# Feed-forward stage: run-time skip of the weights' low-part matmuls, and ScalarE writing the rounded activations of the second and third layers directly

A Trainium2 kernel in raw Bass, reviewed for correctness before it was run.

## The reference

~~~python
import numpy as np
import jax
import jax.numpy as jnp
def _softmax(x, axis=-1):
    return jax.nn.softmax(x, axis=axis)
def _gelu(x):
    return jax.nn.gelu(x, approximate=True)
def _silu(x):
    return jax.nn.silu(x)
def _sigmoid(x):
    return jax.nn.sigmoid(x)
def _layernorm(x, axis=-1, eps=1e-05):
    m = jnp.mean(x, axis=axis, keepdims=True)
    v = jnp.var(x, axis=axis, keepdims=True)
    return (x - m) / jnp.sqrt(v + eps)
def _scatter_add(tgt, idx, src, axis=0):
    return tgt.at[idx].add(src)
def _segment_sum(src, seg, n):
    return jax.ops.segment_sum(src, seg, n)
kernel_name = 'mk_sandwich_d1_jaxref_r8_26acef'
def setup_inputs(seed: int=0):
    np.random.seed(seed)
    _w = jnp.asarray
    def _L0_attn_setup():
        import jax, jax.numpy as jnp
        import numpy as np
        B, S, E, H, P = (2, 256, 128, 16, 256)
        HD = E // H
        key = jax.random.key(seed)
        ks = jax.random.split(key, 10)
        std = E ** (-0.5)
        x = jax.random.normal(ks[0], (B, S, E), jnp.float32)
        Wq = jax.random.normal(ks[1], (E, E), jnp.float32) * std
        Wk = jax.random.normal(ks[2], (E, E), jnp.float32) * std
        Wv = jax.random.normal(ks[3], (E, E), jnp.float32) * std
        Wo = jax.random.normal(ks[4], (E, E), jnp.float32) * std
        rel_key = jax.random.normal(ks[5], (P, HD), jnp.float32) * 0.02
        z = jnp.zeros((E,), jnp.float32)
        return {'x': x, 'Wq': Wq, 'bq': z, 'Wk': Wk, 'bk': z, 'Wv': Wv, 'bv': z, 'Wo': Wo, 'bo': z, 'rel_key': rel_key}
    _L0_attn_in = _L0_attn_setup()
    def _L0_ffn_setup():
        import jax, jax.numpy as jnp
        import numpy as np
        D_IN, D_HID = (128, 512)
        def _ternary(key, shape):
            return jax.random.randint(key, shape, -1, 2).astype(jnp.float32)
        def _tlin(x, w, s):
            return jnp.einsum('bsi,oi->bso', x, w) * s
        key = jax.random.key(seed)
        ks = jax.random.split(key, 12)
        inv = lambda fan: 1.0 / np.sqrt(fan).astype(np.float32)
        return {'x': jax.random.normal(ks[0], (4, 256, D_IN), dtype=jnp.float32), 'w1_w': _ternary(ks[1], (D_HID, D_IN)), 'w1_s': jax.random.uniform(ks[2], (D_HID,), dtype=jnp.float32) * inv(D_IN), 'w2_w': _ternary(ks[3], (D_HID, D_IN)), 'w2_s': jax.random.uniform(ks[4], (D_HID,), dtype=jnp.float32) * inv(D_IN), 'h1_w': _ternary(ks[5], (D_HID, D_HID)), 'h1_s': jax.random.uniform(ks[6], (D_HID,), dtype=jnp.float32) * inv(D_HID), 'h2_w': _ternary(ks[7], (D_HID, D_HID)), 'h2_s': jax.random.uniform(ks[8], (D_HID,), dtype=jnp.float32) * inv(D_HID), 'w3_w': _ternary(ks[9], (D_IN, D_HID)), 'w3_s': jax.random.uniform(ks[10], (D_IN,), dtype=jnp.float32) * inv(D_HID)}
    _L0_ffn_in = _L0_ffn_setup()
    _d = {'L0_attn_x': _L0_attn_in['x'], 'L0_attn_Wq': _L0_attn_in['Wq'], 'L0_attn_bq': _L0_attn_in['bq'], 'L0_attn_Wk': _L0_attn_in['Wk'], 'L0_attn_bk': _L0_attn_in['bk'], 'L0_attn_Wv': _L0_attn_in['Wv'], 'L0_attn_bv': _L0_attn_in['bv'], 'L0_attn_Wo': _L0_attn_in['Wo'], 'L0_attn_bo': _L0_attn_in['bo'], 'L0_attn_rel_key': _L0_attn_in['rel_key'], 'L0_ffn_w1_w': _L0_ffn_in['w1_w'], 'L0_ffn_w1_s': _L0_ffn_in['w1_s'], 'L0_ffn_w2_w': _L0_ffn_in['w2_w'], 'L0_ffn_w2_s': _L0_ffn_in['w2_s'], 'L0_ffn_h1_w': _L0_ffn_in['h1_w'], 'L0_ffn_h1_s': _L0_ffn_in['h1_s'], 'L0_ffn_h2_w': _L0_ffn_in['h2_w'], 'L0_ffn_h2_s': _L0_ffn_in['h2_s'], 'L0_ffn_w3_w': _L0_ffn_in['w3_w'], 'L0_ffn_w3_s': _L0_ffn_in['w3_s']}
    _x0 = _d['L0_attn_x']
    _d['L0_attn_x'] = jax.random.normal(jax.random.fold_in(jax.random.key(seed), 1), (4, 1024, 128), dtype=_x0.dtype)
    del _x0
    return _d
def reference(L0_attn_x, L0_attn_Wq, L0_attn_bq, L0_attn_Wk, L0_attn_bk, L0_attn_Wv, L0_attn_bv, L0_attn_Wo, L0_attn_bo, L0_attn_rel_key, L0_ffn_w1_w, L0_ffn_w1_s, L0_ffn_w2_w, L0_ffn_w2_s, L0_ffn_h1_w, L0_ffn_h1_s, L0_ffn_h2_w, L0_ffn_h2_s, L0_ffn_w3_w, L0_ffn_w3_s):
    def _L0_attn_ref(x, Wq, bq, Wk, bk, Wv, bv, Wo, bo, rel_key):
        import jax, jax.numpy as jnp
        import numpy as np
        B, S, E, H, P = (2, 256, 128, 16, 256)
        HD = E // H
        b, s, e = x.shape
        p, hd = rel_key.shape
        h = e // hd
        scale = hd ** (-0.5)
        def split_heads(t):
            return t.reshape(b, s, h, hd).transpose(0, 2, 1, 3)
        q = split_heads(x @ Wq + bq)
        k = split_heads(x @ Wk + bk)
        v = split_heads(x @ Wv + bv)
        scores = jnp.einsum('bhid,bhjd->bhij', q, k)
        rel = jnp.einsum('bhid,pd->bhip', q, rel_key)
        i = jnp.arange(s)[:, None]
        j = jnp.arange(s)[None, :]
        rel_idx = jnp.clip(j - i + p - 1, 0, p - 1)
        bias = jnp.take_along_axis(rel, jnp.broadcast_to(rel_idx[None, None], (b, h, s, s)), axis=3)
        causal = j <= i
        logits = jnp.where(causal[None, None], (scores + bias) * scale, -jnp.inf)
        attn = jax.nn.softmax(logits, axis=-1)
        out = jnp.einsum('bhij,bhjd->bhid', attn, v)
        out = out.transpose(0, 2, 1, 3).reshape(b, s, e)
        return out @ Wo + bo
    def _L0_ffn_ref(x, w1_w, w1_s, w2_w, w2_s, h1_w, h1_s, h2_w, h2_s, w3_w, w3_s):
        import jax, jax.numpy as jnp
        import numpy as np
        D_IN, D_HID = (128, 512)
        def _ternary(key, shape):
            return jax.random.randint(key, shape, -1, 2).astype(jnp.float32)
        def _tlin(x, w, s):
            return jnp.einsum('bsi,oi->bso', x, w) * s
        h = jax.nn.silu(_tlin(x, w1_w, w1_s)) * _tlin(x, w2_w, w2_s)
        h = jax.nn.gelu(_tlin(h, h1_w, h1_s), approximate=False)
        h = jax.nn.gelu(_tlin(h, h2_w, h2_s), approximate=False)
        return _tlin(h, w3_w, w3_s)
    x = L0_attn_x
    x = x + _layernorm(_L0_attn_ref(_layernorm(x, axis=-1), L0_attn_Wq, L0_attn_bq, L0_attn_Wk, L0_attn_bk, L0_attn_Wv, L0_attn_bv, L0_attn_Wo, L0_attn_bo, L0_attn_rel_key), axis=-1)
    x = x + _layernorm(_L0_ffn_ref(_layernorm(x, axis=-1), L0_ffn_w1_w, L0_ffn_w1_s, L0_ffn_w2_w, L0_ffn_w2_s, L0_ffn_h1_w, L0_ffn_h1_s, L0_ffn_h2_w, L0_ffn_h2_s, L0_ffn_w3_w, L0_ffn_w3_s), axis=-1)
    return x
_drawn_inputs = setup_inputs
def setup_inputs(seed=0):
    import zlib
    import numpy as np
    out = dict(_drawn_inputs(seed))
    spreads = {'L0_attn_bq': (0.0, 0.1),
     'L0_attn_bk': (0.0, 0.8),
     'L0_attn_bv': (0.0, 0.1),
     'L0_attn_bo': (0.0, 0.1)}
    factors = {'L0_attn_rel_key': 7.261}
    for name, (base, spread) in spreads.items():
        noise = np.random.default_rng([zlib.crc32(name.encode()), seed]).standard_normal(out[name].shape)
        drawn = base * np.exp(spread * noise) if base else spread * noise
        out[name] = jnp.asarray(drawn.astype(out[name].dtype))
    for name, factor in factors.items():
        out[name] = (out[name] * factor).astype(out[name].dtype)
    return out
~~~

## The kernel before

This version passed the check below.

Parts that the change does not touch are left out, as marked.

~~~python
import concourse.bass as bass
from concourse import mybir
from contextlib import ExitStack
F32 = mybir.dt.float32
F32R = mybir.dt.float32r
BF16 = mybir.dt.bfloat16
ALU = mybir.AluOpType
ACT = mybir.ActivationFunctionType
AX = mybir.AxisListType
B, S, E = 4, 1024, 128
HD, H = 8, 16
P = 256
HID = 512
TOK = B * S
BLK = 128
NB = S // BLK
HG = 4
UNITS = B * H // HG
PARTS = 3
ROWS = PARTS * PARTS * HD
KROWS = 96
EPS = 1e-5
SCALE = float(HD) ** -0.5
MASKED = -1.0e30
GROUPS = [(0,), (1, 7), (2, 6), (3, 5), (4,)]
NG = len(GROUPS)
STEPS = NG * HG
RCH = 16
CHUNKS = 2 * BLK // RCH
HALF = CHUNKS // 2
QB = HG * NB
BG = H // HG
UNIT_QK = PARTS * HD * HG * S
KINDS = 3
BIASCOLS = QB * KINDS * BLK
FC = 512
NC = S // FC
NT = FC // 128
NZ = 4
HC = HID // 128
# ... lines 41 to 55 left out
def build(nc, ctx, x, Wq, bq, Wk, bk, Wv, bv, Wo, bo, rel, w1, s1, w2, s2, h1, sh1, h2, sh2, w3, s3, out):
    def sb(name, shape, dt=F32, where=ctx):
        return where.enter_context(nc.sbuf_tensor(name, shape, dt))
    def ps(name, shape, where=ctx):
        return where.enter_context(nc.psum_tensor(name, shape, F32))
    def sem(name):
        return ctx.enter_context(nc.semaphore(name))
    q_dram = nc.dram_tensor("q_dram", [UNITS, PARTS, HD, HG, S], BF16, kind="Internal")
    k_dram = nc.dram_tensor("k_dram", [UNITS, HD, PARTS, HG, S], BF16, kind="Internal")
    m_dram = nc.dram_tensor("m_dram", [UNITS, PARTS, HG, S], BF16, kind="Internal")
    v_dram = nc.dram_tensor("v_dram", [B, BG, 128, NB, HG, 32], F32, kind="Internal")
    g_dram = nc.dram_tensor("g_dram", [HD, PARTS, P], BF16, kind="Internal")
    gx_dram = nc.dram_tensor("gx_dram", [HD, 2], F32, kind="Internal")
# ... lines 69 to 118 left out
    LNS = 5
    PRT = 14
    with nc.Block() as block:
        @block.sync
        def _(sp):
            for dst, src in ((wq_sb[:, :], Wq), (wk_sb[:, :], Wk), (wv_sb[:, :], Wv),
# ... lines 125 to 128 left out
                             (rel_t[:, :], ap(rel.tensor, 0, [[1, HD], [HD, P]]))):
                sp.dma_start(dst, src).then_inc(s_par, 16)
            sp.dma_start(xin[:, :, :], ap(x.tensor, 0, [[E, 128], [128 * E, NB], [1, E]])).then_inc(s_xin, 16)
            sp.wait_ge(s_gs, 8)
            sp.dma_start(g_dram.ap(), rel_p[:, :, :]).then_inc(s_gst, 16)
# ... lines 134 to 141 left out
            def batch(b, first):
                sp.wait_ge(s_xh, b + 1)
                nxt = (b + 1) % B
                sp.dma_start(xin[:, :, :], ap(x.tensor, nxt * (S * E), [[E, 128], [128 * E, NB], [1, E]])).then_inc(s_xin, 16)
                sp.wait_ge(s_vst, b + 1)
                for g in range(BG):
# ... lines 148 to 185 left out
        def _(dve):
            dve.wait_ge(s_par, 8 * 16)
            nc.vector.tensor_tensor(kb_c[:, :], bk_c[:, :], r0_c[:, :], ALU.add).then_inc(s_gs, 1)
            nc.vector.tensor_scalar(rel_s[:, :], rel_t[:, :], rel_t[:, 0:1], None, ALU.subtract).then_inc(s_gs, 1)
            dve.wait_ge(s_gs, 2)
            nc.vector.tensor_reduce(out=gx[:, 0:1], in_=rel_s[:, :], op=ALU.max, axis=AX.X).then_inc(s_gs, 1)
            nc.vector.tensor_reduce(out=gx[:, 1:2], in_=rel_s[:, :], op=ALU.min, axis=AX.X).then_inc(s_gs, 1)
            nc.vector.tensor_copy(rel_p[:, 0, :], rel_s[:, :]).then_inc(s_gs, 1)
            dve.wait_ge(s_gs, 5)
# ... lines 195 to 201 left out
            def batch(b, first):
# ... lines 203 to 214 left out
                ln_wait(2)
                nc.vector.tensor_scalar(var_e[:, :], mv[:, :, 1], EPS, None, ALU.add).then_inc(s_ln, 1)
                dve.wait_ge(s_std, b + 1)
                nc.vector.reciprocal(rstd[:, :], std[:, :]).then_inc(s_ln, 1)
# ... lines 219 to 228 left out
                dve.wait_ge(s_kf, b + 1)
                nc.vector.tensor_reduce(out=k_ext[:, 0:1], in_=kf[:, :], op=ALU.max, axis=AX.X).then_inc(s_part, 1)
                nc.vector.tensor_reduce(out=k_ext[:, 1:2], in_=kf[:, :], op=ALU.min, axis=AX.X).then_inc(s_part, 1)
                dve.wait_ge(s_qf, b + 1)
                nc.vector.tensor_scalar(q_pos[:, :], qf[:, :], 0.0, None, ALU.max).then_inc(s_part, 1)
                nc.vector.tensor_scalar(q_neg[:, :], qf[:, :], 0.0, None, ALU.min).then_inc(s_part, 1)
                part_wait(2)
                nc.vector.tensor_tensor(k_ext[:, :], k_ext[:, :], g_ext[:, :], ALU.add).then_inc(s_part, 1)
# ... lines 237 to 302 left out
        def _(pe):
            pe.wait_ge(s_par, 8 * 16)
            pe.wait_ge(s_pool, 8)
            def batch(b, first):
# ... lines 307 to 328 left out
                for t in range(NB):
                    last = nc.tensor.matmul(p_v[:, t * 128:(t + 1) * 128], xT[:, t * 128:(t + 1) * 128], wv_sb[:, :],
                                            start=True, stop=True)
                last.then_inc(s_v, 1)
                pe.wait_ge(s_part, b * PRT + 6)
                for j in range(2):
                    c = slice(j * 512, (j + 1) * 512)
                    nc.tensor.matmul(p_tr[0:H, c], k_sel[:, 0, :], q_pos[:, c], start=True, stop=False)
                    nc.tensor.matmul(p_tr[0:H, c], k_sel[:, 1, :], q_neg[:, c], start=False, stop=True).then_inc(s_u, 1)
            turns(pe, B, batch)
    pone.close()
# ... lines 340 to 370 left out
    ACT_CH = set(range(HALF, HALF + 4))
    NDVE = CHUNKS - len(ACT_CH)
    def dve_count(c):
        return sum(1 for k in range(c + 1) if k not in ACT_CH)
    def act_count(c):
        return sum(1 for k in range(c + 1) if k in ACT_CH)
    def tile_cols(g):
        col, got = 0, []
        for j in GROUPS[g]:
            got.append((j, col, NB - j))
            col += (NB - j) * BLK
        return got
    def pv_pieces(g):
        got = []
        for j, col, _ in tile_cols(g):
            i = j * BLK
            while i < S:
                end = min(S, (i // 512 + 1) * 512)
                got.append((j, col + i - j * BLK, i, end))
                i = end
        return got
    def bias_q(buf, kind, c):
        r = (c % HALF) * RCH
        return bias[buf][:, 0:BIASCOLS].rearrange("p (q k r) -> p k q r", k=KINDS, r=BLK)[:, kind, :, r:r + RCH]
    with nc.Block() as block:
        @block.sync
        def _(sp):
# ... lines 398 to 408 left out
            for p in range(2):
                load_qk(p, p)
                load_v(p, p)
            with sp.Fori(0, UNITS // 2 - 1) as i:
                for p in range(2):
                    sp.wait_ge(t_s, i * (2 * STEPS) + (p + 1) * STEPS)
# ... lines 415 to 418 left out
        def _(pool):
# ... lines 420 to 432 left out
            for c in range(HALF):
                masks((dve_count(c), c + 1), 0, c)
            with pool.Fori(0, UNITS // 2 - 1) as i:
                for p in range(2):
                    for c in range(HALF):
                        masks((i * (2 * NDVE) + (p + 1) * NDVE + dve_count(c), i * (2 * HALF) + (p + 1) * HALF + c + 1),
                              1 - p, c)
            for c in range(HALF):
                masks(((UNITS - 1) * NDVE + dve_count(c), (UNITS - 1) * HALF + c + 1), 1, c)
        @block.tensor
        def _(pe):
            def scores(T, p, s, first=False):
# ... lines 445 to 448 left out
                for j, col, n in tile_cols(g):
                    i, c = j * BLK, col
                    while i < S:
                        w = min(S - i, 512 - c % 512)
                        last = nc.tensor.matmul(tile[:, c:c + w], k_sb[p][:, h * S + j * BLK:h * S + (j + 1) * BLK],
                                                q_sb[p][:, h * S + i:h * S + i + w], start=True, stop=True)
                        i, c = i + w, c + w
                last.then_inc(t_s, 1)
            def relative(before, p, c, first=False):
# ... lines 458 to 460 left out
                q = q_sb[p][:, :].rearrange("k (q r) -> k r q", r=BLK)
                bank = p_b[c % 2]
                for k in range(RCH):
                    r = (c % HALF) * RCH + k
                    w0 = P - 1 - r if c < HALF else BLK - 1 - r
                    last = nc.tensor.matmul(bank[:, k * QB:(k + 1) * QB], rel_w[:, w0:w0 + BLK], q[:, r, :],
                                            start=True, stop=True)
                last.then_inc(t_bmm, 1)
            def copies(u_dve, u_act, c):
                if c >= 2:
                    return u_dve + dve_count(c - 2), u_act + act_count(c - 2)
                k = CHUNKS - 2 + c
                return u_dve - NDVE + dve_count(k), u_act - len(ACT_CH) + act_count(k)
            def values(need_exp, p, g, piece):
                pieces = pv_pieces(g)
                if piece >= len(pieces):
                    return
                if piece == 0:
                    pe.wait_ge(t_exp, need_exp)
                j, c, i, end = pieces[piece]
                for h in range(HG):
                    last = nc.tensor.matmul(p_o[32 * h:32 * h + 32, i:end], v_sb[p][:, j, h * 32:(h + 1) * 32],
                                            probs[(p + g) % 2][:, h, c:c + end - i],
                                            start=(j == 0), stop=(j == (3 if end <= 512 else 4)))
                if piece == len(pieces) - 1:
                    last.then_inc(t_pv, 1)
            def unit(u, p, last_unit):
                T0 = u * STEPS
                for s in range(HG, STEPS):
# ... lines 490 to 497 left out
                    if not last_unit:
                        c = s - HG
                        if c == 0:
                            pe.wait_ge(t_q[1 - p], 2 * loads_next(u, p))
                        relative(copies((u + 1) * NDVE, (u + 1) * len(ACT_CH), c), 1 - p, c)
                if last_unit:
                    values(T0 + STEPS, p, NG - 1, 0)
# ... lines 505 to 511 left out
                for n in range(NB):
                    last = nc.tensor.transpose(p_o[:, n * BLK:(n + 1) * BLK], o_raw[:, n * BLK:(n + 1) * BLK], ident[:, :])
                last.then_inc(t_otr, 1)
            turn = [None]
            def loads(u, p):
                return turn[0] * 16 + 16
            def loads_next(u, p):
                return turn[0] * 16 + 16 + 16 * p
            pe.wait_ge(t_q[0], 32)
            for c in range(CHUNKS):
                relative(copies(0, 0, c) if c >= 2 else None, 0, c, first=c < 2)
            pe.wait_ge(t_k[0], 16)
            for s in range(HG):
                scores(s, 0, s, first=s < 2)
            turn[0] = 0
            unit(0, 0, False)
            unit(1, 1, False)
            with pe.Fori(1, UNITS // 2 - 1) as i:
                turn[0] = i
                for p in range(2):
                    unit(i * 2 + p, p, False)
            turn[0] = UNITS // 2 - 1
            unit(UNITS - 2, 0, False)
            unit(UNITS - 1, 1, True)
        @block.vector
        def _(dve):
            def add(T, p, s):
                g, h = divmod(s, HG)
                dve.wait_ge(t_s, T + 1)
                for j, col, n in tile_cols(g):
                    nb = min(KINDS, n)
                    start = h * (NB * KINDS * BLK) + j * (KINDS * BLK)
                    term = bias[p][:, start:start + nb * 512].rearrange("p (k x) -> p k x", x=512)[:, :, 0:BLK]
                    cols = p_s[s % 2][:, col:col + nb * BLK].rearrange("p (k x) -> p k x", x=BLK)
                    last = nc.vector.tensor_tensor(cols, cols, term, ALU.add)
                last.then_inc(t_add, 1)
            def copy_bank(n, buf, c):
# ... lines 549 to 551 left out
            def ready(u):
                dve.wait_ge(t_near, u * HALF + HALF)
                dve.wait_ge(t_bev, u * NDVE + NDVE)
                dve.wait_ge(t_beva, u * len(ACT_CH) + len(ACT_CH))
            def unit(u, p, last_unit):
                for s in range(HG, STEPS):
# ... lines 558 to 579 left out
            unit(1, 1, False)
            with dve.Fori(1, UNITS // 2 - 1) as i:
                for p in range(2):
                    unit(i * 2 + p, p, False)
            unit(UNITS - 2, 0, False)
            unit(UNITS - 1, 1, True)
        @block.scalar
        def _(act):
            def exps(u, p, s):
# ... lines 589 to 591 left out
                nc.scalar.activation(probs[(p + g) % 2][:, h, 0:width], p_s[s % 2][:, 0:width], ACT.Exp,
                                     scale=SCALE).then_inc(t_exp, 1)
            def copy_bank(n, buf, c):
                act.wait_ge(t_bmm, n)
# ... lines 596 to 622 left out
            unit(1, 1, False)
            with act.Fori(1, UNITS // 2 - 1) as i:
                for p in range(2):
                    unit(i * 2 + p, p, False)
            unit(UNITS - 2, 0, False)
            unit(UNITS - 1, 1, True)
    ptwo.close()
    two.close()
    stage3(nc, ctx, sb, ps, sem, ident, o_all, x, Wo, bo, w1, s1, w2, s2, h1, sh1, h2, sh2, w3, s3, out)
def stage3(nc, ctx, sb, ps, sem, ident, o_all, x, Wo, bo, w1, s1, w2, s2, h1, sh1, h2, sh2, w3, s3, out):
    wo_sb = sb("wo_sb", [128, 128])
    bo_b = sb("bo_b", [128, NC * NT, 128])
    s1_c, s2_c, sh1_c, sh2_c = (sb(n, [128, HC]) for n in ("s1_c", "s2_c", "sh1_c", "sh2_c"))
    s3_c = sb("s3_c", [128, 1])
    WEIGHTS = [("w1", w1, HC, E), ("w2", w2, HC, E), ("h1", h1, HC, HID), ("h2", h2, HC, HID), ("w3", w3, 1, HID)]
    whi = [sb(f"{n}_hi", [128, cols // 128, rows * 128], F32R) for n, _, rows, cols in WEIGHTS]
    wlo = [sb(f"{n}_lo", [128, cols // 128, rows * 128], F32R) for n, _, rows, cols in WEIGHTS]
    x1_all = sb("x1_all", [128, TOK])
    x1T_hi = sb("x1T_hi", [128, S], F32R)
    x1T_lo = sb("x1T_lo", [128, S], F32R)
    act_f = [sb(f"act_f{k}", [128, HC, FC]) for k in range(NC)]
    xres = sb("xres", [128, NB, 128])
    o_cur = sb("o_cur", [128, NB, 128])
    oT = sb("oT", [128, S])
    y = sb("y", [128, NB, 128])
    zT = sb("zT", [128, S])
    res = sb("res", [128, NB, 128])
    st3, st4 = (sb(n, [128, NB, 6]) for n in ("st3", "st4"))
    mv3, mv4 = (sb(n, [128, NB, 2]) for n in ("mv3", "mv4"))
    ve3, sd3, rs3, nm3, ve4, sd4, rs4 = (sb(n, [128, NB]) for n in ("ve3", "sd3", "rs3", "nm3", "ve4", "sd4", "rs4"))
    nat = ExitStack()
    wnat = [sb(f"{n}_nat", [128, rows, cols], F32, nat) for n, _, rows, cols in WEIGHTS]
    nat.close()
    hid_hi = [[sb(f"hid{k}_{l}_hi", [128, HC, FC], F32R) for l in range(2)] for k in range(NC)]
    hid_lo = [[sb(f"hid{k}_{l}_lo", [128, HC, FC], F32R) for l in range(2)] for k in range(NC)]
    p_z = [ps(f"p_z{k}", [128, FC]) for k in range(NZ)]
    p_pre = [ps(f"p_pre{k}", [128, FC]) for k in range(NC)]
    p_post = [ps(f"p_post{k}", [128, FC]) for k in range(NC)]
    a_alone = sem("a_alone")
    a_small = sem("a_small")
    a_wl = [sem(f"a_wl{n}") for n in range(len(WEIGHTS))]
    a_w = sem("a_w")
    a_whi, a_wlo = sem("a_whi"), sem("a_wlo")
    r_x = sem("r_x")
    r_oc = sem("r_oc")
    r_otr, r_oT = sem("r_otr"), sem("r_oT")
    r_y = sem("r_y")
    r_dv = sem("r_dv")
    r_sd = sem("r_sd")
    r_xtr, r_hi, r_lo = sem("r_xtr"), sem("r_hi"), sem("r_lo")
    f_z = sem("f_z")
    f_act = sem("f_act")
    f_mul = sem("f_mul")
    f_hi, f_lo = sem("f_hi"), sem("f_lo")
    w_zT, w_tr, w_dv, w_sd, w_out = sem("w_zT"), sem("w_tr"), sem("w_dv"), sem("w_sd"), sem("w_out")
    PRE, POST = 15, 6
    ACTS = 3 * HC * NC
    ZT = NC * (2 * HC + 2 * HC + 1)
    TILES = [(0, k, w, o) for k in range(NC) for o in range(HC) for w in range(2)]
    TILES += [(l, k, l + 1, o) for l in (1, 2) for k in range(NC) for o in range(HC)]
    TILES += [(3, k, 4, 0) for k in range(NC)]
    assert len(TILES) == ZT
    def split_of(l, k, o):
        return (l * NC + k) * HC + o
    def reader(idx):
        l, k, w, o = TILES[idx]
        if l == 3:
            return w_zT, NC, k
        if l == 0 and w == 1:
            return f_mul, NC * HC, k * HC + o
        return f_act, ACTS, split_of(l, k, o)
    wbanks = [(w, k, rows) for w, (_, _, rows, cols) in enumerate(WEIGHTS) for k in range(cols // 128)]
    with nc.Block() as block:
        @block.sync
        def _(sp):
            def weight(n):
                sp.dma_start(wnat[n][:, :, :], WEIGHTS[n][1].rearrange("(r p) c -> p r c", p=128)).then_inc(a_wl[n], 16)
            weight(0)
            weight(1)
            for dst, src in [(wo_sb[:, :], Wo), (bo_b[:, :, :], ap(bo.tensor, 0, [[0, 128], [0, NB], [1, 128]])),
                             (s3_c[:, :], s3.rearrange("(p a) -> p a", a=1))] + \
                    [(d[:, :], ap(v.tensor, 0, [[1, 128], [128, HC]]))
                     for d, v in ((s1_c, s1), (s2_c, s2), (sh1_c, sh1), (sh2_c, sh2))]:
                sp.dma_start(dst, src).then_inc(a_small, 16)
            def tokens(n):
                sp.dma_start(xres[:, :, :], ap(x.tensor, n * (S * E), [[E, 128], [128 * E, NB], [1, E]])).then_inc(r_x, 16)
            def store(n):
                sp.wait_ge(w_dv, n * POST + POST)
                sp.dma_start(ap(out.tensor, n * (S * E), [[E, 128], [128 * E, NB], [1, E]]),
                             res[:, :, :]).then_inc(w_out, 16)
            tokens(0)
            for n in range(2, len(WEIGHTS)):
                weight(n)
            sp.wait_ge(r_dv, 9)
            tokens(1)
            def turn(n):
                sp.wait_ge(r_dv, n * PRE + 9)
                tokens(n + 1)
                store(n - 1)
            with sp.Fori(1, B - 1) as n:
                turn(n)
            store(B - 2)
            store(B - 1)
            sp.wait_ge(w_out, 16 * B)
        @block.gpsimd
        def _(pool):
            def gather(n, first):
                if not first:
                    pool.wait_ge(r_otr, n * NC)
                src = o_all[:, bass.ds(n * (NB * 128), NB * 128)].rearrange("p (g n d) -> p n g d", g=BG, n=NB)
                nc.gpsimd.tensor_copy(o_cur[:, :, :].rearrange("p n (g d) -> p n g d", g=BG), src).then_inc(r_oc, 1)
            turns(pool, B, gather)
        @block.tensor
        def _(pe):
            def weight_bank(i):
                w, k, rows = wbanks[i]
                if k == 0:
                    pe.wait_ge(a_wl[w], 16)
                if i >= NZ:
                    pe.wait_ge(a_whi, i - NZ + 1)
                    pe.wait_ge(a_wlo, i - NZ + 1)
                for r in range(rows):
                    last = nc.tensor.transpose(p_z[i % NZ][:, r * 128:(r + 1) * 128],
                                               wnat[w][:, r, k * 128:(k + 1) * 128], ident[:, :])
                last.then_inc(a_w, 1)
            def transposes(dst, src, t0):
                for t in range(NT):
                    last = nc.tensor.transpose(dst[:, t * 128:(t + 1) * 128], src(t0 + t), ident[:, :])
                return last
            def pre_outputs(n, first):
                pe.wait_ge(r_oc, n + 1)
                if not first:
                    pe.wait_ge(r_lo, n * NC)
                for k in range(NC):
                    transposes(p_pre[k], lambda t: o_cur[:, t, :], k * NT).then_inc(r_otr, 1)
            def pre_project(n):
                for k in range(NC):
                    pe.wait_ge(r_oT, n * NC + k + 1)
                    for t in range(NT):
                        c = (k * NT + t) * 128
                        last = nc.tensor.matmul(p_pre[k][:, t * 128:(t + 1) * 128], oT[:, c:c + 128], wo_sb[:, :],
                                                start=True, stop=True)
                    last.then_inc(r_y, 1)
            def pre_hidden(n):
                pe.wait_ge(r_dv, n * PRE + PRE)
                for k in range(NC):
                    transposes(p_pre[k], lambda t: y[:, t, :], k * NT).then_inc(r_xtr, 1)
            def post_transpose(n, first):
                for k in range(NC):
                    pe.wait_ge(w_zT, n * NC + k + 1)
                    if k == 0 and not first:
                        pe.wait_ge(w_dv, n * POST)
                    transposes(p_post[k], lambda t: zT[:, t * 128:(t + 1) * 128], k * NT).then_inc(w_tr, 1)
            def layer(n, l, k, first):
                if l == 0:
                    if k == 0:
                        pe.wait_ge(r_lo, n * NC + NC)
                    hi, lo = [x1T_hi[:, k * FC:(k + 1) * FC]], [x1T_lo[:, k * FC:(k + 1) * FC]]
                else:
                    pe.wait_ge(f_lo, n * ACTS + split_of(l - 1, k, HC - 1) + 1)
                    hi, lo = ([t[k][(l + 1) % 2][:, j, :] for j in range(HC)] for t in (hid_hi, hid_lo))
                for idx, (tl, tk, w, o) in enumerate(TILES):
                    if (tl, tk) != (l, k):
                        continue
                    if idx >= NZ:
                        s, per, place = reader(idx - NZ)
                        pe.wait_ge(s, n * per + place + 1)
                    elif not first:
                        s, per, place = reader(max(i for i in range(ZT) if i % NZ == idx))
                        pe.wait_ge(s, n * per + place + 1 - per)
                    bank = p_z[idx % NZ]
                    cols = slice(o * 128, (o + 1) * 128)
                    for j in range(len(hi)):
                        nc.tensor.matmul(bank[:, :], whi[w][:, j, cols], hi[j], start=(j == 0), stop=False)
                        nc.tensor.matmul(bank[:, :], whi[w][:, j, cols], lo[j], start=False, stop=False)
                        last = nc.tensor.matmul(bank[:, :], wlo[w][:, j, cols], hi[j], start=False,
                                                stop=(j == len(hi) - 1))
                    last.then_inc(f_z, 1)
            pe.wait_ge(a_small, 7 * 16)
            weight_bank(0)
            weight_bank(1)
            pre_outputs(0, True)
            pre_project(0)
            for i in range(2, len(wbanks)):
                weight_bank(i)
            pe.wait_ge(a_wlo, len(wbanks))
            pre_hidden(0)
            def turn(n, first, last):
                if not last:
                    pre_outputs(n + 1, False)
                layer(n, 0, 0, first)
                if not first:
                    post_transpose(n - 1, isinstance(n, int) and n == 1)
                if not last:
                    pre_project(n + 1)
                layer(n, 0, 1, first)
                for l in (1, 2):
                    for k in range(NC):
                        layer(n, l, k, first)
                if not last:
                    pre_hidden(n + 1)
                for k in range(NC):
                    layer(n, 3, k, first)
            turn(0, True, False)
            turn(1, False, False)
            with pe.Fori(2, B - 1) as n:
                turn(n, False, False)
            turn(B - 1, False, True)
            post_transpose(B - 1, False)
        @block.scalar
        def _(act):
            def weight_bank(i):
                w, k, rows = wbanks[i]
                act.wait_ge(a_w, i + 1)
                nc.scalar.activation(whi[w][:, k, :], p_z[i % NZ][:, 0:rows * 128], ACT.Copy).then_inc(a_whi, 1)
            def pre_oT(n, first):
                if not first:
                    act.wait_ge(r_y, n * NC)
                for k in range(NC):
                    act.wait_ge(r_otr, n * NC + k + 1)
                    nc.scalar.activation(oT[:, k * FC:(k + 1) * FC], p_pre[k][:, :], ACT.Copy).then_inc(r_oT, 1)
            def pre_root(n, which):
                act.wait_ge(r_dv, n * PRE + (5, 12)[which])
                nc.scalar.activation(sd3[:, :], ve3[:, :], ACT.Sqrt).then_inc(r_sd, 1)
            def pre_hi(n, first):
                if not first:
                    act.wait_ge(f_z, (n - 1) * ZT + 2 * HC * NC)
                for k in range(NC):
                    act.wait_ge(r_xtr, n * NC + k + 1)
                    nc.scalar.activation(x1T_hi[:, k * FC:(k + 1) * FC], p_pre[k][:, :], ACT.Copy).then_inc(r_hi, 1)
            def activations(n, l, k, first):
                fn, sc = ((ACT.Silu, s1_c), (ACT.Gelu, sh1_c), (ACT.Gelu, sh2_c))[l]
                if l == 0 and not first:
                    act.wait_ge(f_lo, n * ACTS + split_of(2, k, HC - 1) + 1 - ACTS)
                for idx, (tl, tk, w, o) in enumerate(TILES):
                    if (tl, tk) == (l, k) and not (l == 0 and w == 1):
                        act.wait_ge(f_z, n * ZT + idx + 1)
                        nc.scalar.activation(act_f[k][:, o, :], p_z[idx % NZ][:, :], fn,
                                             scale=sc[:, o:o + 1]).then_inc(f_act, 1)
            def outputs(n, first):
                if not first:
                    act.wait_ge(w_tr, n * NC)
                for k in range(NC):
                    idx = ZT - NC + k
                    act.wait_ge(f_z, n * ZT + idx + 1)
                    nc.scalar.activation(zT[:, k * FC:(k + 1) * FC], p_z[idx % NZ][:, :], ACT.Copy,
                                         scale=s3_c[:, 0:1]).then_inc(w_zT, 1)
            def post_root(n):
                act.wait_ge(w_dv, n * POST + 3)
                nc.scalar.activation(sd4[:, :], ve4[:, :], ACT.Sqrt).then_inc(w_sd, 1)
            act.wait_ge(a_small, 7 * 16)
            weight_bank(0)
            weight_bank(1)
            pre_oT(0, True)
            pre_root(0, 0)
            for i in range(2, 6):
                weight_bank(i)
            pre_root(0, 1)
            for i in range(6, len(wbanks)):
                weight_bank(i)
            pre_hi(0, True)
            def turn(n, first, last):
                activations(n, 0, 0, first)
                if not last:
# ... lines 887 to 900 left out
                outputs(n, first)
            turn(0, True, False)
            with act.Fori(1, B - 1) as n:
                turn(n, False, False)
            turn(B - 1, False, True)
            post_root(B - 1)
        @block.vector
        def _(dve):
            def weight_bank(i):
                w, k, rows = wbanks[i]
                dve.wait_ge(a_whi, i + 1)
                nc.vector.tensor_tensor(wlo[w][:, k, :], p_z[i % NZ][:, 0:rows * 128],
                                        whi[w][:, k, :].bitcast(F32), ALU.subtract).then_inc(a_wlo, 1)
            def statistics(st, mv, ve, src, chain, base, k):
                for t in range(NB):
                    last = nc.vector.bn_stats(st[:, t, :], src(t))
                last.then_inc(chain, 1)
                wait_alone(dve, chain, base + k, a_alone)
# ... lines 919 to 921 left out
                dve.wait_ge(chain, base + k + 1)
                nc.vector.tensor_scalar(ve[:, :], mv[:, :, 1], EPS, None, ALU.add).then_inc(chain, 1)
            def pre_step(ins, n, k):
                ins.then_inc(r_dv, 1)
# ... lines 926 to 930 left out
            def x1_rows(n):
                return x1_all[:, bass.ds(n * S, S)].rearrange("p (t e) -> p t e", e=E)
            def pre_y(n, first):
                if not first:
# ... lines 935 to 962 left out
                    nc.vector.tensor_tensor(x1T_lo[:, c], p_pre[k][:, :], x1T_hi[:, c].bitcast(F32),
                                            ALU.subtract).then_inc(r_lo, 1)
            def post_statistics(n):
                for k in range(NC):
                    dve.wait_ge(w_tr, n * NC + k + 1)
                statistics(st4, mv4, ve4, lambda t: p_post[t // NT][:, (t % NT) * 128:(t % NT + 1) * 128],
                           w_dv, n * POST, 1)
            def post_out(n, first):
                dve.wait_ge(w_sd, n + 1)
                nc.vector.reciprocal(rs4[:, :], sd4[:, :]).then_inc(w_dv, 1)
                dve.wait_ge(w_dv, n * POST + 4)
                if not first:
                    dve.wait_ge(w_out, n * 16)
                for t in range(NB):
                    last = nc.vector.tensor_scalar(res[:, t, :], p_post[t // NT][:, (t % NT) * 128:(t % NT + 1) * 128],
                                                   mv4[:, t, 0:1], rs4[:, t:t + 1], ALU.subtract, ALU.mult)
                last.then_inc(w_dv, 1)
                dve.wait_ge(w_dv, n * POST + 5)
                nc.vector.tensor_tensor(res[:, :, :], res[:, :, :], x1_rows(n), ALU.add).then_inc(w_dv, 1)
            def split(n, l, k, o):
                src, place = act_f[k][:, o, :], split_of(l, k, o)
                nc.vector.tensor_copy(hid_hi[k][l % 2][:, o, :], src).then_inc(f_hi, 1)
                dve.wait_ge(f_hi, n * ACTS + place + 1)
                nc.vector.tensor_tensor(hid_lo[k][l % 2][:, o, :], src, hid_hi[k][l % 2][:, o, :].bitcast(F32),
                                        ALU.subtract).then_inc(f_lo, 1)
            def gated(n, k):
                for o in range(HC):
                    idx = TILES.index((0, k, 1, o))
                    dve.wait_ge(f_z, n * ZT + idx + 1)
                    dve.wait_ge(f_act, n * ACTS + split_of(0, k, o) + 1)
                    nc.vector.scalar_tensor_tensor(out=act_f[k][:, o, :], in0=p_z[idx % NZ][:, :],
                                                   scalar=s2_c[:, o:o + 1], in1=act_f[k][:, o, :],
                                                   op0=ALU.mult, op1=ALU.mult).then_inc(f_mul, 1)
                    dve.wait_ge(f_mul, n * (NC * HC) + k * HC + o + 1)
                    split(n, 0, k, o)
            def splits(n, l, k):
                for o in range(HC):
                    dve.wait_ge(f_act, n * ACTS + split_of(l, k, o) + 1)
                    split(n, l, k, o)
            dve.wait_ge(a_small, 7 * 16)
            weight_bank(0)
            weight_bank(1)
            pre_y(0, True)
            pre_x1(0)
            for i in range(2, 6):
                weight_bank(i)
            pre_xh(0)
            for i in range(6, len(wbanks)):
                weight_bank(i)
            pre_lo(0)
            def turn(n, first, last):
                gated(n, 0)
                if not last:
                    pre_y(n + 1, False)
                gated(n, 1)
                if not first:
                    post_statistics(n - 1)
                splits(n, 1, 0)
                if not last:
                    pre_x1(n + 1)
                if not first:
                    post_out(n - 1, isinstance(n, int) and n == 1)
                splits(n, 1, 1)
                splits(n, 2, 0)
                if not last:
                    pre_xh(n + 1)
                splits(n, 2, 1)
                if not last:
                    pre_lo(n + 1)
            turn(0, True, False)
            turn(1, False, False)
            with dve.Fori(2, B - 1) as n:
                turn(n, False, False)
            turn(B - 1, False, True)
            post_statistics(B - 1)
            post_out(B - 1, False)
_INS = ['L0_attn_x', 'L0_attn_Wq', 'L0_attn_bq', 'L0_attn_Wk', 'L0_attn_bk', 'L0_attn_Wv', 'L0_attn_bv', 'L0_attn_Wo',
        'L0_attn_bo', 'L0_attn_rel_key', 'L0_ffn_w1_w', 'L0_ffn_w1_s', 'L0_ffn_w2_w', 'L0_ffn_w2_s', 'L0_ffn_h1_w',
        'L0_ffn_h1_s', 'L0_ffn_h2_w', 'L0_ffn_h2_s', 'L0_ffn_w3_w', 'L0_ffn_w3_s']
def kernel(**inputs):
    import numpy as _np
    import concourse.bacc as _bacc
    from concourse import mybir as _mybir
    from concourse.bass_utils import run_bass_kernel_spmd as _run
    nc = _bacc.Bacc("TRN2", target_bir_lowering=False, num_devices=1)
    arrays, args = {}, []
    for name in _INS:
        a = _np.ascontiguousarray(inputs[name])
        arrays[f"in_{name}_dram"] = a
        args.append(nc.dram_tensor(f"in_{name}_dram", a.shape, _mybir.dt.from_np(a.dtype), kind="ExternalInput").ap())
    args.append(nc.dram_tensor("out_dram", (B, S, E), _mybir.dt.float32, kind="ExternalOutput").ap())
    attention_ffn(nc, *args)
    r = _run(nc, [arrays], core_ids=[0])
    return r.results[0]["out_dram"]
~~~

## The change

The feed-forward stage splits weights and activations into float32r high and low parts. The change computes a run-time flag from the weights' low parts. When every low part is zero, as with ternary weights, TensorE takes a branch that drops one of the three matmuls per product. For layers 1 and 2, ScalarE now evaluates the activation a second time straight into `hid_hi`, which takes the rounding copy off VectorE. Bank reuse on TensorE then follows `f_hi` for those layers.

~~~diff
--- before.py
+++ after.py
@@ -648,8 +648,11 @@
     zT = sb("zT", [128, S])
     res = sb("res", [128, NB, 128])
     st3, st4 = (sb(n, [128, NB, 6]) for n in ("st3", "st4"))
     mv3, mv4 = (sb(n, [128, NB, 2]) for n in ("mv3", "mv4"))
+    low_max = sb("low_max", [128, len(WEIGHTS)])
+    low_any = sb("low_any", [128, 1])
+    low_flag = sb("low_flag", [1, 1], mybir.dt.int32)
     ve3, sd3, rs3, nm3, ve4, sd4, rs4 = (sb(n, [128, NB]) for n in ("ve3", "sd3", "rs3", "nm3", "ve4", "sd4", "rs4"))
     nat = ExitStack()
     wnat = [sb(f"{n}_nat", [128, rows, cols], F32, nat) for n, _, rows, cols in WEIGHTS]
     nat.close()
@@ -662,8 +665,10 @@
     a_small = sem("a_small")
     a_wl = [sem(f"a_wl{n}") for n in range(len(WEIGHTS))]
     a_w = sem("a_w")
     a_whi, a_wlo = sem("a_whi"), sem("a_wlo")
+    a_low = sem("a_low")
+    a_sum = sem("a_sum")
     r_x = sem("r_x")
     r_oc = sem("r_oc")
     r_otr, r_oT = sem("r_otr"), sem("r_oT")
     r_y = sem("r_y")
@@ -689,9 +694,11 @@
         if l == 3:
             return w_zT, NC, k
         if l == 0 and w == 1:
             return f_mul, NC * HC, k * HC + o
-        return f_act, ACTS, split_of(l, k, o)
+        if l == 0:
+            return f_act, ACTS, split_of(l, k, o)
+        return f_hi, ACTS, split_of(l, k, o)
     wbanks = [(w, k, rows) for w, (_, _, rows, cols) in enumerate(WEIGHTS) for k in range(cols // 128)]
     with nc.Block() as block:
         @block.sync
         def _(sp):
@@ -772,9 +779,9 @@
                     pe.wait_ge(w_zT, n * NC + k + 1)
                     if k == 0 and not first:
                         pe.wait_ge(w_dv, n * POST)
                     transposes(p_post[k], lambda t: zT[:, t * 128:(t + 1) * 128], k * NT).then_inc(w_tr, 1)
-            def layer(n, l, k, first):
+            def layer(n, l, k, first, low_parts):
                 if l == 0:
                     if k == 0:
                         pe.wait_ge(r_lo, n * NC + NC)
                     hi, lo = [x1T_hi[:, k * FC:(k + 1) * FC]], [x1T_lo[:, k * FC:(k + 1) * FC]]
@@ -793,10 +800,11 @@
                     bank = p_z[idx % NZ]
                     cols = slice(o * 128, (o + 1) * 128)
                     for j in range(len(hi)):
                         nc.tensor.matmul(bank[:, :], whi[w][:, j, cols], hi[j], start=(j == 0), stop=False)
-                        nc.tensor.matmul(bank[:, :], whi[w][:, j, cols], lo[j], start=False, stop=False)
-                        last = nc.tensor.matmul(bank[:, :], wlo[w][:, j, cols], hi[j], start=False,
+                        if low_parts:
+                            nc.tensor.matmul(bank[:, :], wlo[w][:, j, cols], hi[j], start=False, stop=False)
+                        last = nc.tensor.matmul(bank[:, :], whi[w][:, j, cols], lo[j], start=False,
                                                 stop=(j == len(hi) - 1))
                     last.then_inc(f_z, 1)
             pe.wait_ge(a_small, 7 * 16)
             weight_bank(0)
@@ -806,29 +814,40 @@
             for i in range(2, len(wbanks)):
                 weight_bank(i)
             pe.wait_ge(a_wlo, len(wbanks))
             pre_hidden(0)
-            def turn(n, first, last):
+            def turn(n, first, last, low_parts):
+                def layer_of(l, k):
+                    layer(n, l, k, first, low_parts)
                 if not last:
                     pre_outputs(n + 1, False)
-                layer(n, 0, 0, first)
+                layer_of(0, 0)
                 if not first:
                     post_transpose(n - 1, isinstance(n, int) and n == 1)
                 if not last:
                     pre_project(n + 1)
-                layer(n, 0, 1, first)
+                layer_of(0, 1)
                 for l in (1, 2):
                     for k in range(NC):
-                        layer(n, l, k, first)
+                        layer_of(l, k)
                 if not last:
                     pre_hidden(n + 1)
                 for k in range(NC):
-                    layer(n, 3, k, first)
-            turn(0, True, False)
-            turn(1, False, False)
-            with pe.Fori(2, B - 1) as n:
-                turn(n, False, False)
-            turn(B - 1, False, True)
+                    layer_of(3, k)
+            def batches(low_parts):
+                turn(0, True, False, low_parts)
+                turn(1, False, False, low_parts)
+                with pe.Fori(2, B - 1) as n:
+                    turn(n, False, False, low_parts)
+                turn(B - 1, False, True, low_parts)
+            pe.wait_ge(a_low, 3)
+            nc.tensor.matmul(p_post[0][0:1, 0:128], low_any[:, :], ident[:, :], start=True, stop=True).then_inc(a_sum, 1)
+            pe.wait_ge(a_low, 4)
+            low = pe.value_load(low_flag[0:1, 0:1], min_val=0, max_val=1)
+            with pe.If(low > 0):
+                batches(True)
+            with pe.If(low < 1):
+                batches(False)
             post_transpose(B - 1, False)
         @block.scalar
         def _(act):
             def weight_bank(i):
@@ -858,8 +877,11 @@
                     if (tl, tk) == (l, k) and not (l == 0 and w == 1):
                         act.wait_ge(f_z, n * ZT + idx + 1)
                         nc.scalar.activation(act_f[k][:, o, :], p_z[idx % NZ][:, :], fn,
                                              scale=sc[:, o:o + 1]).then_inc(f_act, 1)
+                        if l > 0:
+                            nc.scalar.activation(hid_hi[k][l % 2][:, o, :], p_z[idx % NZ][:, :], fn,
+                                                 scale=sc[:, o:o + 1]).then_inc(f_hi, 1)
             def outputs(n, first):
                 if not first:
                     act.wait_ge(w_tr, n * NC)
                 for k in range(NC):
@@ -980,9 +1002,10 @@
                 dve.wait_ge(w_dv, n * POST + 5)
                 nc.vector.tensor_tensor(res[:, :, :], res[:, :, :], x1_rows(n), ALU.add).then_inc(w_dv, 1)
             def split(n, l, k, o):
                 src, place = act_f[k][:, o, :], split_of(l, k, o)
-                nc.vector.tensor_copy(hid_hi[k][l % 2][:, o, :], src).then_inc(f_hi, 1)
+                if l == 0:
+                    nc.vector.tensor_copy(hid_hi[k][l % 2][:, o, :], src).then_inc(f_hi, 1)
                 dve.wait_ge(f_hi, n * ACTS + place + 1)
                 nc.vector.tensor_tensor(hid_lo[k][l % 2][:, o, :], src, hid_hi[k][l % 2][:, o, :].bitcast(F32),
                                         ALU.subtract).then_inc(f_lo, 1)
             def gated(n, k):
@@ -1009,8 +1032,19 @@
             pre_xh(0)
             for i in range(6, len(wbanks)):
                 weight_bank(i)
             pre_lo(0)
+            dve.wait_ge(a_wlo, len(wbanks))
+            for w in range(len(WEIGHTS)):
+                last = nc.vector.tensor_reduce(out=low_max[:, w:w + 1], in_=wlo[w][:, :, :].bitcast(F32), op=ALU.max,
+                                               axis=AX.XY, apply_absolute_value=True)
+            last.then_inc(a_low, 1)
+            dve.wait_ge(a_low, 1)
+            nc.vector.tensor_scalar(low_max[:, :], low_max[:, :], 0.0, None, ALU.is_gt).then_inc(a_low, 1)
+            dve.wait_ge(a_low, 2)
+            nc.vector.tensor_reduce(out=low_any[:, :], in_=low_max[:, :], op=ALU.max, axis=AX.X).then_inc(a_low, 1)
+            dve.wait_ge(a_sum, 1)
+            nc.vector.tensor_reduce(out=low_flag[:, :], in_=p_post[0][0:1, 0:128], op=ALU.max, axis=AX.X).then_inc(a_low, 1)
             def turn(n, first, last):
                 gated(n, 0)
                 if not last:
                     pre_y(n + 1, False)
~~~

## The check

The check is the build for the chip, then a run in the instruction-level simulator with its race detector on. The run must end, and the outputs must be finite and agree with the reference within bounds. The ways it can end:

A. it passes
B. a data race: two accesses to the same memory (SBUF, PSUM or DRAM) that nothing orders, a PSUM bank conflict among them
C. a semaphore race: a wait that different increments can meet, or an increment or clear that is not ordered with a wait and can change what the wait sees
D. deadlock or hang: instructions wait on each other for ever, whether the build finds the cycle, the simulator stops, or the run times out
E. NaN or inf turns up in an output or on the way
F. wrong values: finite, but they differ from the reference by more than the check allows
G. a read of memory that was never written or still holds another tile's data, or an access out of bounds
H. the build refuses the kernel: no space, an operand or instruction that the hardware rules do not allow, or a check of the builder such as low-precision accumulation
I. the chip stops the program with an error

## The review, before the run

**Flag path.** DVE waits `a_wlo` for all banks, reduces each `wlo` into its own `low_max` column, then thresholds and reduces, with `a_low` at 1, 2 and 3. PE waits 3, transposes `low_any` into `p_post[0]` by matmul and raises `a_sum`. DVE reduces that row into `low_flag` (`a_low` 4), and PE waits 4 before `value_load`. Every cell read has been written. The next write to `p_post[0]` is `post_transpose(0)`, after the `a_low` 4 wait. There is no cycle, because `pre_lo(0)` needs only `pre_hidden(0)`, which PE issues earlier.

**Branches.** Both bodies raise `f_z`, `r_otr`, `r_y`, `r_xtr` and `w_tr` equally, so the other engines' counts hold. `start` and `stop` stay on the first and last matmul. Ternary values should be exact in float32r, so the false branch loses nothing. `value_load`, `If`, `AX.XY` and `apply_absolute_value` are new builder calls and carry a small risk.

**Space.** The stage holds about 193 KiB per partition; the new tiles add a few bytes.

**`hid_hi` as a buffer.** ACT writes index 1 in layer 1 and index 0 in layer 2, each after the tile's `f_z`. PE has by then finished the layer that read the old contents. DVE's old subtract is ordered through `f_lo`, PE and `f_z`. The overlap with `wnat` is closed because ACT waited every `a_w`.

**`p_z` reuse.** ACT now reads each layer-1 and layer-2 bank twice, and the second read raises `f_hi`, so moving `reader` to `f_hi` is needed. DVE supplies at most 8 of each batch's 24 increments. A PE wait of `n*24+9` or more therefore implies the ACT read it needs. Next-batch DVE increments cannot come early, because `gated` first waits for that batch's `f_act`.

**`f_hi` as a counter: the least trusted place.** It now has two producers. DVE raises it for places 0–7 (layer 0), and ACT raises it for places 8–23. DVE still uses absolute counts in `split`: `dve.wait_ge(f_hi, n * ACTS + place + 1)`. That works only if all 8 DVE increments precede ACT's first one.

Take batch 0. ACT's first `f_hi` increment is for tile (1,0,0), index 16, after `f_z` reaches 17.
- PE's `layer(1, 0)` waits `f_lo >= 4`, which covers only chunk k=0 of layer 0.
- Index 16 reuses the bank of index 12, so it waits `f_act >= 7`, an ACT counter.
- The latest DVE progress PE has seen is from index 15, whose reader is index 11: `f_mul >= 6`, the gating multiply of (0,1,1).

The copies and subtracts of (0,1,1), (0,1,2) and (0,1,3) are therefore unordered with ACT's increment. Indices 17 and 19 wait for further `f_mul` values, but index 16 has already released ACT. `post_root` cannot restore the order here, since batch 0 has no previous batch. `pre_root(1, 0)` can only wait for `pre_y`, which precedes `gated(0, 1)` on DVE.

Concretely, DVE reaches `split(0, 0, 1, 3)` with `f_hi` at 7, issues its copy and waits for 8. ACT's increment for (1,0,0) can supply the eighth count while the copy is in flight. The subtract then reads `hid_hi[1][0][:, 3, :]` with nothing ordering it after the copy. The Trainium skill's VectorE page says that a same-engine read after write without a semaphore can be stale.

Timing does not put this out of reach. After `f_mul` 6, DVE has roughly seven short operations before its last copy lands. PE has index 15, eight matmuls at index 16 and two activations. Both take a few microseconds.

The rest of the kernel keeps one semaphore per producer (`a_whi`/`a_wlo`, `t_bev`/`t_beva`). A second semaphore for ACT's high parts would close this.

**Chances.** A 8%, B 8%, C 73%, D 2%, E 1%, F 2%, G 1%, H 5%, I 0%.

Forecast: C

## The result

The version failed with a semaphore race.

~~~text
SemaphoreRace: Activation (I-7576) increments semaphore 172:f_hi from 8 to 9 and is not ordered after DVE (I-8073)'s wait for it >= 6, which can be met by DVE (I-8071) (incremented it to 6) and also by this update: on hardware the wait may pass after either.
~~~

## The repair

A later version passed the same check. Against the failing version:

~~~diff
--- before.py
+++ after.py
@@ -673,37 +673,39 @@
     r_otr, r_oT = sem("r_otr"), sem("r_oT")
     r_y = sem("r_y")
     r_dv = sem("r_dv")
     r_sd = sem("r_sd")
     r_xtr, r_hi, r_lo = sem("r_xtr"), sem("r_hi"), sem("r_lo")
     f_z = sem("f_z")
     f_act = sem("f_act")
     f_mul = sem("f_mul")
     f_hi, f_lo = sem("f_hi"), sem("f_lo")
+    f_ghi = sem("f_ghi")
     w_zT, w_tr, w_dv, w_sd, w_out = sem("w_zT"), sem("w_tr"), sem("w_dv"), sem("w_sd"), sem("w_out")
     PRE, POST = 15, 6
     ACTS = 3 * HC * NC
+    GHI = 2 * HC * NC
     ZT = NC * (2 * HC + 2 * HC + 1)
     TILES = [(0, k, w, o) for k in range(NC) for o in range(HC) for w in range(2)]
     TILES += [(l, k, l + 1, o) for l in (1, 2) for k in range(NC) for o in range(HC)]
     TILES += [(3, k, 4, 0) for k in range(NC)]
     assert len(TILES) == ZT
     def split_of(l, k, o):
         return (l * NC + k) * HC + o
     def reader(idx):
         l, k, w, o = TILES[idx]
         if l == 3:
             return w_zT, NC, k
         if l == 0 and w == 1:
             return f_mul, NC * HC, k * HC + o
         if l == 0:
             return f_act, ACTS, split_of(l, k, o)
-        return f_hi, ACTS, split_of(l, k, o)
+        return f_ghi, GHI, split_of(l, k, o) - NC * HC
     wbanks = [(w, k, rows) for w, (_, _, rows, cols) in enumerate(WEIGHTS) for k in range(cols // 128)]
     with nc.Block() as block:
         @block.sync
         def _(sp):
             def weight(n):
                 sp.dma_start(wnat[n][:, :, :], WEIGHTS[n][1].rearrange("(r p) c -> p r c", p=128)).then_inc(a_wl[n], 16)
             weight(0)
             weight(1)
             for dst, src in [(wo_sb[:, :], Wo), (bo_b[:, :, :], ap(bo.tensor, 0, [[0, 128], [0, NB], [1, 128]])),
@@ -874,19 +876,19 @@
                 if l == 0 and not first:
                     act.wait_ge(f_lo, n * ACTS + split_of(2, k, HC - 1) + 1 - ACTS)
                 for idx, (tl, tk, w, o) in enumerate(TILES):
                     if (tl, tk) == (l, k) and not (l == 0 and w == 1):
                         act.wait_ge(f_z, n * ZT + idx + 1)
                         nc.scalar.activation(act_f[k][:, o, :], p_z[idx % NZ][:, :], fn,
                                              scale=sc[:, o:o + 1]).then_inc(f_act, 1)
                         if l > 0:
                             nc.scalar.activation(hid_hi[k][l % 2][:, o, :], p_z[idx % NZ][:, :], fn,
-                                                 scale=sc[:, o:o + 1]).then_inc(f_hi, 1)
+                                                 scale=sc[:, o:o + 1]).then_inc(f_ghi, 1)
             def outputs(n, first):
                 if not first:
                     act.wait_ge(w_tr, n * NC)
                 for k in range(NC):
                     idx = ZT - NC + k
                     act.wait_ge(f_z, n * ZT + idx + 1)
                     nc.scalar.activation(zT[:, k * FC:(k + 1) * FC], p_z[idx % NZ][:, :], ACT.Copy,
                                          scale=s3_c[:, 0:1]).then_inc(w_zT, 1)
             def post_root(n):
@@ -999,19 +1001,21 @@
                     last = nc.vector.tensor_scalar(res[:, t, :], p_post[t // NT][:, (t % NT) * 128:(t % NT + 1) * 128],
                                                    mv4[:, t, 0:1], rs4[:, t:t + 1], ALU.subtract, ALU.mult)
                 last.then_inc(w_dv, 1)
                 dve.wait_ge(w_dv, n * POST + 5)
                 nc.vector.tensor_tensor(res[:, :, :], res[:, :, :], x1_rows(n), ALU.add).then_inc(w_dv, 1)
             def split(n, l, k, o):
                 src, place = act_f[k][:, o, :], split_of(l, k, o)
                 if l == 0:
                     nc.vector.tensor_copy(hid_hi[k][l % 2][:, o, :], src).then_inc(f_hi, 1)
-                dve.wait_ge(f_hi, n * ACTS + place + 1)
+                    dve.wait_ge(f_hi, n * (NC * HC) + place + 1)
+                else:
+                    dve.wait_ge(f_ghi, n * GHI + place - NC * HC + 1)
                 nc.vector.tensor_tensor(hid_lo[k][l % 2][:, o, :], src, hid_hi[k][l % 2][:, o, :].bitcast(F32),
                                         ALU.subtract).then_inc(f_lo, 1)
             def gated(n, k):
                 for o in range(HC):
                     idx = TILES.index((0, k, 1, o))
                     dve.wait_ge(f_z, n * ZT + idx + 1)
                     dve.wait_ge(f_act, n * ACTS + split_of(0, k, o) + 1)
                     nc.vector.scalar_tensor_tensor(out=act_f[k][:, o, :], in0=p_z[idx % NZ][:, :],
                                                    scalar=s2_c[:, o:o + 1], in1=act_f[k][:, o, :],
~~~

## Which parts matter

Each of these was run through the same check:

- only the part of the repair at lines 682 to 682 (from `w_zT, w_tr, w_dv, w_sd, w_out = sem("w_zT"), sem("w_tr"), sem("w_dv"),`) of the failing version: failed with a semaphore race, as before
- only the part of the repair at lines 685 to 685 (from `ZT = NC * (2 * HC + 2 * HC + 1)`) of the failing version: failed with a semaphore race, as before
- the repair without its part at lines 700 to 700 (from `return f_hi, ACTS, split_of(l, k, o)`) of the failing version: deadlocked ("DeadlockException: Deadlock detected! / simulate(): machine quiescent with 52 timeline(s) still parked — deadlock: /   core 0 I-6609: parked on DeviceAcquire { device: Engine { engine: PE, component: WAIT_STAGE }, role: OTHER, parts: DeviceParts { mask: 65535, mode: 0 } }")
- the repair without its part at lines 883 to 883 (from `scale=sc[:, o:o + 1]).then_inc(f_hi, 1)`) of the failing version: failed with a semaphore race, as before
- the repair without its part at lines 1008 to 1008 (from `dve.wait_ge(f_hi, n * ACTS + place + 1)`) of the failing version: deadlocked ("DeadlockException: Deadlock detected! / simulate(): machine quiescent with 18 timeline(s) still parked — deadlock: /   core 0 I-6645: parked on SemWait { wait: SyncWait { sync_type: semaphore, id: 173, ant_name: Some("f_lo"), wait_mode: sem_ge_imm, wait_value: Some(12), wait_reg: None }, receive_overhead_ns: 12 }")

## Why

**The fault.** After the change `f_hi` has two producers. DVE raises it in `split` for layer 0, places 0–7 (`if l == 0:` … `.then_inc(f_hi, 1)`). ACT raises it in `activations` for layers 1 and 2 (`if l > 0:` … `.then_inc(f_hi, 1)`). DVE still waits for absolute counts, `dve.wait_ge(f_hi, n * ACTS + place + 1)`. For layer 0 these counts all name their own copies only if all eight DVE increments of the batch precede ACT's first one. In batch 0 nothing orders them so.

**The message, counted out in batch 0.** The update "from 8 to 9" is ACT's first `f_hi` increment, for tile (1,0,0), index 16. The wait for 6 is place 5, `split(0, 0, 1, 1)`.

- ACT's increment follows `f_z >= 17`, so PE's index 16.
- `layer(1, 0)` waits `f_lo >= 4`, which is chunk 0 only. Index 16 waits `reader(12)`, which is `f_act >= 7`, raised by ACT.
- Index 15 waits `reader(11)`, which is `f_mul >= 6`, raised by the gating multiply of (0,1,1).

PE's latest knowledge of DVE is therefore that multiply. DVE's wait for 5 comes before it in program order and is ordered. The copy that raises `f_hi` to 6 and the wait for 6 come after it and are not. That is why 6 is the count named. By the same argument the waits for 7 and 8 are unordered too, though the message prints one.

In the simulated run all eight DVE increments had landed before ACT's. The objection is to missing order, not to a wrong value seen.

**What removes it.** The repair gives each producer its own semaphore.

- ACT's increment moves to `f_ghi` (line 883). Left on `f_hi`, the race returns as before.
- Line 1008 splits the wait. Layer 0 waits `f_hi` at 8 per batch, and layers 1 and 2 wait `f_ghi` at 16 per batch. Without this part DVE, in `splits(0, 1, 0)`, needs `f_hi >= 9` before the subtract that would raise `f_lo` to 9, but only 8 increments arrive. Later in its own stream, PE's `layer(2, 0)` waits `f_lo >= 12`. That is the count in the printed deadlock.
- Line 700 moves `reader` to `f_ghi`. Without it PE's index 20 waits `reader(16)`, `f_hi >= 9`, while DVE stops at 8. DVE's next copies lie in batch 1, behind `splits(0, 1, 1)`. Those need `f_act >= 13`, which needs index 20. The printed line shows only an instruction parked on PE's wait stage, so this chain comes from the code.

The declarations (lines 682 and 685) do nothing alone: each failed as before. The other parts need them.

This is a cure. After it, a `f_hi` count can be met only by DVE's copies, so the subtract really waits for the copy it reads.

The weight flag, `pe.If` and the reordered matmuls have nothing to do with it, and ACT's second activation into `hid_hi` is at fault only through the semaphore it raises. The repair keeps them all and passes.

**Not settled.** The message shows batch 0 only. Whether later batches race too depends partly on ACT's left-out turn order. PE's old `f_hi` wait through `reader` also counted two producers. The review's arithmetic makes it sound by value, but no run shows whether the detector would object to it.

## On a chip

Harm on a chip is possible but not run: if ACT's increment lands while a DVE copy into `hid_hi` is in flight, the subtract starts early, and the Trainium skill's VectorE page says a same-engine read after write with no semaphore can read stale data, so `hid_lo` could be wrong. From the code, the named wait for 6 leaves little chance, since PE must run indices 15 and 16 and ACT two activations first; the wait for 8 is the closer one. No timing of this kernel on a chip is shown.

## The review in hindsight

The review named the fault and chose the right letter. The deciding step was to ask what PE last knew of DVE when it released index 16: "The latest DVE progress PE has seen is from index 15, whose reader is index 11: `f_mul >= 6`". That line also predicts the count in the message, because the first DVE wait on `f_hi` after that multiply is the one for 6.

The review worked its example at the eighth count, and the tool named the sixth. Both follow from the same missing order, and the review listed the copy of (0,1,1) among the unordered ones. Its proposed cure, "A second semaphore for ACT's high parts", is what the repair does. There is no real flaw in the chain.

## What to carry to other kernels

When a change moves some of a semaphore's increments to another engine, recheck every wait on it: with increments of 1, as here, an absolute count names one event only if every increment that is not meant to meet it is ordered after the wait or after the increments that are meant to meet it. Trace the second producer back through its waits to the last progress of the first producer it is sure of; a wait for the first producer's own increments after that point is open. Giving each producer its own semaphore cured it here, but increments, waits and per-trip totals must move together: here leaving one wait behind turned the race into a deadlock.
